# Splitting the last tile's gate, square and transpose chain into two parts at the kernel's tail

A Trainium2 kernel in raw Bass, reviewed for correctness before it was run.

## The reference

~~~python
import numpy as np
import jax
import jax.numpy as jnp
def _softmax(x, axis=-1):
    return jax.nn.softmax(x, axis=axis)
def _gelu(x):
    return jax.nn.gelu(x, approximate=True)
def _silu(x):
    return jax.nn.silu(x)
def _sigmoid(x):
    return jax.nn.sigmoid(x)
def _layernorm(x, axis=-1, eps=1e-05):
    m = jnp.mean(x, axis=axis, keepdims=True)
    v = jnp.var(x, axis=axis, keepdims=True)
    return (x - m) / jnp.sqrt(v + eps)
def _scatter_add(tgt, idx, src, axis=0):
    return tgt.at[idx].add(src)
def _segment_sum(src, seg, n):
    return jax.ops.segment_sum(src, seg, n)
kernel_name = 'mk_prb_d1_jaxref_r8_69f707'
def setup_inputs(seed: int=0):
    np.random.seed(seed)
    _w = jnp.asarray
    def _L0_attn_setup():
        import jax, jax.numpy as jnp
        import numpy as np
        B, S, D = (8, 256, 128)
        EPS = 1e-07
        def _loc_weights(steps):
            idx = jnp.arange(steps)
            location = jnp.abs(idx[None, :] - idx[:, None]).astype(jnp.float32)
            lw = 1.0 / (location + EPS) * (location != 0).astype(jnp.float32)
            return lw
        key = jax.random.key(seed)
        kx, kw = jax.random.split(key)
        x = jax.random.normal(kx, (B, S, D), dtype=jnp.float32)
        limit = float(np.sqrt(6.0 / (D + D)))
        W = jax.random.uniform(kw, (D, D), dtype=jnp.float32, minval=-limit, maxval=limit)
        b = jnp.zeros((D,), dtype=jnp.float32)
        return {'x': x, 'W': W, 'b': b}
    _L0_attn_in = _L0_attn_setup()
    def _L0_ffn_setup():
        import jax, jax.numpy as jnp
        import numpy as np
        BS, SLEN, DIM = (1, 256, 128)
        NUM_EXPERTS, TOP_K = (8, 2)
        HID = 176
        def _masked_grouped_mm(x, w, onehot):
            g = jnp.einsum('tk,gnk->tgn', x, w, preferred_element_type=jnp.float32)
            return jnp.einsum('tgn,tg->tn', g, onehot)
        def moe_forward(x, gate_w, expert_bias, w_up, w_down, shared_w_up, shared_w_down):
            bs, slen, dim = x.shape
            xf = x.reshape(-1, dim)
            scores = jax.nn.sigmoid((xf @ gate_w.T).astype(jnp.float32))
            biased = scores + expert_bias
            _, sel = jax.lax.top_k(biased, TOP_K)
            top_scores = jnp.take_along_axis(scores, sel, axis=-1)
            flat_sel = sel.reshape(-1)
            counts = jnp.bincount(flat_sel, length=NUM_EXPERTS)
            order = jnp.argsort(flat_sel, stable=True)
            scores_sorted = top_scores.reshape(-1)[order]
            token_ids = order // TOP_K
            routed_in = (xf[token_ids] * scores_sorted[:, None]).astype(x.dtype)
            seg = jnp.repeat(jnp.arange(NUM_EXPERTS), counts, total_repeat_length=flat_sel.shape[0])
            onehot = jax.nn.one_hot(seg, NUM_EXPERTS, dtype=jnp.float32)
            h = _masked_grouped_mm(routed_in.astype(jnp.bfloat16), w_up.astype(jnp.bfloat16), onehot)
            h = jnp.square(jax.nn.relu(h.astype(jnp.bfloat16)))
            routed_out = _masked_grouped_mm(h.astype(jnp.bfloat16), w_down.astype(jnp.bfloat16), onehot)
            routed_out = routed_out.astype(jnp.bfloat16).astype(x.dtype)
            hs = jnp.square(jax.nn.relu(xf @ shared_w_up.T))
            shared_out = hs @ shared_w_down.T
            combined = jnp.zeros((flat_sel.shape[0], dim), routed_out.dtype).at[order].set(routed_out)
            out = combined.reshape(-1, TOP_K, dim).sum(axis=1) + shared_out
            return out.reshape(bs, slen, dim)
        key = jax.random.key(seed)
        k = jax.random.split(key, 6)
        s = 0.02
        return {'x': jax.random.normal(k[0], (BS, SLEN, DIM), jnp.float32), 'gate_w': jax.random.normal(k[1], (NUM_EXPERTS, DIM), jnp.float32) * s, 'expert_bias': jnp.zeros((NUM_EXPERTS,), jnp.float32), 'w_up': jax.random.normal(k[2], (NUM_EXPERTS, HID, DIM), jnp.float32) * s, 'w_down': jax.random.normal(k[3], (NUM_EXPERTS, DIM, HID), jnp.float32) * s, 'shared_w_up': jax.random.normal(k[4], (HID, DIM), jnp.float32) * s, 'shared_w_down': jax.random.normal(k[5], (DIM, HID), jnp.float32) * s}
    _L0_ffn_in = _L0_ffn_setup()
    _d = {'L0_attn_x': _L0_attn_in['x'], 'L0_attn_W': _L0_attn_in['W'], 'L0_attn_b': _L0_attn_in['b'], 'L0_ffn_gate_w': _L0_ffn_in['gate_w'], 'L0_ffn_expert_bias': _L0_ffn_in['expert_bias'], 'L0_ffn_w_up': _L0_ffn_in['w_up'], 'L0_ffn_w_down': _L0_ffn_in['w_down'], 'L0_ffn_shared_w_up': _L0_ffn_in['shared_w_up'], 'L0_ffn_shared_w_down': _L0_ffn_in['shared_w_down']}
    _x0 = _d['L0_attn_x']
    _d['L0_attn_x'] = jax.random.normal(jax.random.fold_in(jax.random.key(seed), 1), (16, 256, 128), dtype=_x0.dtype)
    del _x0
    return _d
def reference(L0_attn_x, L0_attn_W, L0_attn_b, L0_ffn_gate_w, L0_ffn_expert_bias, L0_ffn_w_up, L0_ffn_w_down, L0_ffn_shared_w_up, L0_ffn_shared_w_down):
    def _L0_attn_ref(x, W, b):
        import jax, jax.numpy as jnp
        import numpy as np
        B, S, D = (8, 256, 128)
        EPS = 1e-07
        def _loc_weights(steps):
            idx = jnp.arange(steps)
            location = jnp.abs(idx[None, :] - idx[:, None]).astype(jnp.float32)
            lw = 1.0 / (location + EPS) * (location != 0).astype(jnp.float32)
            return lw
        steps = x.shape[1]
        x_tran = jnp.matmul(x, W) + b
        weights = jnp.einsum('bsd,btd->bst', x_tran, x)
        lw = _loc_weights(steps)
        weights = jnp.exp(jnp.tanh(weights * lw))
        off_diag = 1.0 - jnp.eye(steps, dtype=weights.dtype)
        weights = weights * off_diag
        weights = weights / (jnp.sum(weights, axis=-1, keepdims=True) + EPS)
        return jnp.matmul(weights, x)
    def _L0_ffn_ref(x, gate_w, expert_bias, w_up, w_down, shared_w_up, shared_w_down):
        import jax, jax.numpy as jnp
        import numpy as np
        BS, SLEN, DIM = (1, 256, 128)
        NUM_EXPERTS, TOP_K = (8, 2)
        HID = 176
        def _masked_grouped_mm(x, w, onehot):
            g = jnp.einsum('tk,gnk->tgn', x, w, preferred_element_type=jnp.float32)
            return jnp.einsum('tgn,tg->tn', g, onehot)
        def moe_forward(x, gate_w, expert_bias, w_up, w_down, shared_w_up, shared_w_down):
            bs, slen, dim = x.shape
            xf = x.reshape(-1, dim)
            scores = jax.nn.sigmoid((xf @ gate_w.T).astype(jnp.float32))
            biased = scores + expert_bias
            _, sel = jax.lax.top_k(biased, TOP_K)
            top_scores = jnp.take_along_axis(scores, sel, axis=-1)
            flat_sel = sel.reshape(-1)
            counts = jnp.bincount(flat_sel, length=NUM_EXPERTS)
            order = jnp.argsort(flat_sel, stable=True)
            scores_sorted = top_scores.reshape(-1)[order]
            token_ids = order // TOP_K
            routed_in = (xf[token_ids] * scores_sorted[:, None]).astype(x.dtype)
            seg = jnp.repeat(jnp.arange(NUM_EXPERTS), counts, total_repeat_length=flat_sel.shape[0])
            onehot = jax.nn.one_hot(seg, NUM_EXPERTS, dtype=jnp.float32)
            h = _masked_grouped_mm(routed_in.astype(jnp.bfloat16), w_up.astype(jnp.bfloat16), onehot)
            h = jnp.square(jax.nn.relu(h.astype(jnp.bfloat16)))
            routed_out = _masked_grouped_mm(h.astype(jnp.bfloat16), w_down.astype(jnp.bfloat16), onehot)
            routed_out = routed_out.astype(jnp.bfloat16).astype(x.dtype)
            hs = jnp.square(jax.nn.relu(xf @ shared_w_up.T))
            shared_out = hs @ shared_w_down.T
            combined = jnp.zeros((flat_sel.shape[0], dim), routed_out.dtype).at[order].set(routed_out)
            out = combined.reshape(-1, TOP_K, dim).sum(axis=1) + shared_out
            return out.reshape(bs, slen, dim)
        return moe_forward(x, gate_w, expert_bias, w_up, w_down, shared_w_up, shared_w_down)
    x = L0_attn_x
    xn = _layernorm(x, axis=-1)
    x = x + _L0_attn_ref(xn, L0_attn_W, L0_attn_b) + _L0_ffn_ref(xn, L0_ffn_gate_w, L0_ffn_expert_bias, L0_ffn_w_up, L0_ffn_w_down, L0_ffn_shared_w_up, L0_ffn_shared_w_down)
    return x
_drawn_inputs = setup_inputs
def setup_inputs(seed=0):
    import zlib
    import numpy as np
    out = dict(_drawn_inputs(seed))
    spreads = {'L0_attn_b': (0.0, 0.8), 'L0_ffn_expert_bias': (0.0, 0.8)}
    factors = {'L0_ffn_gate_w': 8.0,
     'L0_ffn_w_up': 8.0,
     'L0_ffn_w_down': 8.0,
     'L0_ffn_shared_w_up': 3.717,
     'L0_ffn_shared_w_down': 3.457}
    for name, (base, spread) in spreads.items():
        noise = np.random.default_rng([zlib.crc32(name.encode()), seed]).standard_normal(out[name].shape)
        drawn = base * np.exp(spread * noise) if base else spread * noise
        out[name] = jnp.asarray(drawn.astype(out[name].dtype))
    for name, factor in factors.items():
        out[name] = (out[name] * factor).astype(out[name].dtype)
    return out
~~~

## The kernel before

This version passed the check below.

~~~python
from contextlib import ExitStack
import concourse.bass as bass
from concourse import mybir
ALU = mybir.AluOpType
ACT = mybir.ActivationFunctionType
F32 = mybir.dt.float32
BF16 = mybir.dt.bfloat16
I32 = mybir.dt.int32
U32 = mybir.dt.uint32
P = 128
D = 128
S = 256
E = 8
HID = 176
TAIL = HID - P
NH = E * HID
KT = NH // P
Q = 2
TILES = 4
CH = TILES * P
LN_EPS = 1e-5
ATT_EPS = 1e-7
W_AT, GATE_AT, B_AT, EB_AT, EARLY = 0, D, D + 32, D + 33, D + 33 + E
SUP_AT, SDOWN_AT, STAIL_AT, LATE = 0, 192, 192 + D, 192 + D + D
def moe_attention_kernel(nc, x, early, late, up, down, out):
    NCH = x.shape[0]
    with ExitStack() as ctx:
        def sb(name, shape, dt=F32):
            return ctx.enter_context(nc.sbuf_tensor(name, shape, dt))
        def ps(name, shape, dt=F32):
            return ctx.enter_context(nc.psum_tensor(name, shape, dt))
        def sem(name):
            return ctx.enter_context(nc.semaphore(name))
        early_sb = sb("early_sb", [P, EARLY])
        late_sb = sb("late_sb", [P, LATE])
        up_raw = sb("up_raw", [P, NH])
        down_raw = sb("down_raw", [P, KT, D])
        upT = sb("upT", [P, NH], BF16)
        downT = sb("downT", [P, KT, D], BF16)
        W_sb = early_sb[:, W_AT:W_AT + D]
        gateT = early_sb[:, GATE_AT:GATE_AT + 32]
        b_sb = early_sb[:, B_AT:B_AT + 1]
        ebias = early_sb[:, EB_AT:EB_AT + E]
        supT = late_sb[:, SUP_AT:SUP_AT + 192]
        sdown_main = late_sb[:, SDOWN_AT:SDOWN_AT + D]
        sdown_tail = late_sb[:, STAIL_AT:STAIL_AT + D]
        ident = sb("ident", [P, P])
        dist_i = sb("dist_i", [P, 3 * P], I32)
        dist = sb("dist", [P, 3 * P])
        inv_dist = sb("inv_dist", [P, 3 * P])
        decay = sb("decay", [P, 4 * P])
        iota_i = sb("iota_i", [P, E], I32)
        iota_e = sb("iota_e", [P, E])
        minus_half = sb("minus_half", [P, TILES])
        x_sb = sb("x_sb", [P, NCH, TILES, D])
        stats = sb("stats", [P, TILES, 6])
        meanvar = sb("meanvar", [P, 2, TILES, 2])
        var_eps = sb("var_eps", [P, TILES])
        rstd = sb("rstd", [P, 2, TILES])
        xn = sb("xn", [P, NCH, TILES, D + 2])
        xnT = sb("xnT", [P, 4, CH])
        xnTb = sb("xnTb", [P, 4, CH], BF16)
        projT = sb("projT", [P, 2, CH])
        weighted = sb("weighted", [P, 2, Q, 2 * S])
        probs = sb("probs", [P, 2, Q, 2 * S])
        rowsum = sb("rowsum", [P, Q, 2])
        rownorm = sb("rownorm", [P, Q, 2])
        resid = sb("resid", [P, 2, TILES, D])
        final = sb("final", [P, NCH, TILES, D])
        expneg = sb("expneg", [P, P])
        onep = sb("onep", [P, TILES, E])
        scores = sb("scores", [P, TILES, E])
        biased = sb("biased", [P, TILES, E])
        top8 = sb("top8", [P, TILES, E])
        top8_at = sb("top8_at", [P, TILES, E], U32)
        match = sb("match", [P, 2, TILES, E])
        chosen = sb("chosen", [P, TILES, E])
        gates = sb("gates", [P, 2, TILES, E])
        gated = sb("gated", [P, TILES, NH], BF16)
        hidden = sb("hidden", [P, TILES, NH], BF16)
        hiddenT = sb("hiddenT", [P, 2, TILES, KT, P], BF16)
        srelu = sb("srelu", [P, 2, CH + S])
        shidden = sb("shidden", [P, 2, CH + S])
        h_ps = ps("h_ps", [P, 3 * CH])
        dots_ps = ps("dots", [P, CH])
        small = ps("small", [P, CH])
        side = ps("side", [P, CH])
        out_ps = ps("out_ps", [P, 2 * CH])
        x_loaded = [sem(f"x_loaded{c}") for c in range(NCH)]
        early_loaded, late_loaded = sem("early_loaded"), sem("late_loaded")
        up_loaded, down_loaded = sem("up_loaded"), sem("down_loaded")
        up_cast, down_cast = sem("up_cast"), sem("down_cast")
        ident_step, ident_made = sem("ident_step"), sem("ident_made")
        iotas_made, ones_set, halves_set = sem("iotas_made"), sem("ones_set"), sem("halves_set")
        iota_e_made, decay_step, inverse_made, decay_made = (
            sem("iota_e_made"), sem("decay_step"), sem("inverse_made"), sem("decay_made"))
        stats_step, stats_ready, rstd_step, rstd_ready, xn_ready = (
            sem("stats_step"), sem("stats_ready"), sem("rstd_step"), sem("rstd_ready"), sem("xn_ready"))
        first_xn_ready, match_ready, gate_step = sem("first_xn_ready"), sem("match_ready"), sem("gate_step")
        xT_made, xT_taken, xTb_ready = sem("xT_made"), sem("xT_taken"), sem("xTb_ready")
        logits_made, logits_taken = sem("logits_made"), sem("logits_taken")
        expT_made, expT_taken = sem("expT_made"), sem("expT_taken")
        proj_made, proj_taken = sem("proj_made"), sem("proj_taken")
        dots_made, dots_taken = sem("dots_made"), sem("dots_taken")
        tanh_done, exp_done, masked = sem("tanh_done"), sem("exp_done"), sem("masked")
        attn_made, attn_step, attn_taken = sem("attn_made"), sem("attn_step"), sem("attn_taken")
        topk_step, gates_ready = sem("topk_step"), sem("gates_ready")
        h_made, h_taken, squared = sem("h_made"), sem("h_taken"), sem("squared")
        hT_loaded = [[sem(f"hT_loaded{par}{t}") for t in range(TILES)] for par in range(2)]
        sup_made, sup_taken, sup_squared = sem("sup_made"), sem("sup_taken"), sem("sup_squared")
        out_made, final_ready, stored = sem("out_made"), sem("final_ready"), sem("stored")
        WARM = 12
        def wait(engine, s, value):
            if value > 0:
                engine.wait_ge(s, value)
        def proj_bank(c):
            return small if c else side
        LAST = NCH - 1
        def shared_bank(c):
            if c == 0:
                return out_ps[:, 0:CH]
            return (small if c == LAST else side)[:, :]
        def dots_bank(c, q):
            return out_ps[:, CH:2 * CH] if c == 0 and q == 1 else dots_ps[:, :]
        def out_bank(c, h):
            if c < LAST:
                return out_ps[:, h * CH:h * CH + 2 * P]
            return (dots_ps if h else small)[:, 0:2 * P]
        def out_at(c, t):
            return out_bank(c, t // 2)[:, (t % 2) * P:(t % 2 + 1) * P]
        def hT_count(c):
            return 16 * (c // 2 + 1)
        block = ctx.enter_context(nc.Block())
        @block.sync
        def _(sp):
            def load_x(c):
                sp.dma_start(x_sb[:, c, :, :].rearrange("p t d -> p (t d)"), x[c, :, :]).then_inc(x_loaded[c], 16)
            def turn(c, t):
                sp.wait_ge(squared, TILES * c + t + 1)
                wait(sp, out_made, TILES * (c - 2) + t + 1)
                sp.dma_start_transpose(hiddenT[:, c % 2, t, :, :], hidden[:, t, :]).then_inc(hT_loaded[c % 2][t], 16)
            def store_last(h):
                sp.wait_ge(final_ready, LAST + h + 1)
                sp.dma_start(out[LAST, :, 2 * h * D:(2 * h + 2) * D],
                             final[:, LAST, 2 * h:2 * h + 2, :].rearrange("p t d -> p (t d)")).then_inc(stored, 16)
            def store(c):
                sp.wait_ge(final_ready, c + 1)
                sp.dma_start(out[c, :, :], final[:, c, :, :].rearrange("p t d -> p (t d)")).then_inc(stored, 16)
            sp.dma_start(x_sb[:, 0, 0:2, :].rearrange("p t d -> p (t d)"), x[0, :, 0:2 * D]).then_inc(x_loaded[0], 16)
            load_x(1)
            sp.dma_start(late_sb[:, :], late).then_inc(late_loaded, 16)
            for c in range(2, NCH):
                load_x(c)
            for k in range(1, NCH):
                turn(k - 1, 0)
                turn(k - 1, 1)
                turn(k - 1, 2)
                if k >= 2:
                    store(k - 2)
                turn(k - 1, 3)
            for t in range(TILES):
                turn(LAST, t)
            store(LAST - 1)
            store_last(0)
            store_last(1)
            sp.wait_ge(stored, 16 * (NCH + 1))
        @block.gpsimd
        def _(pool):
            g = nc.gpsimd
            g.iota(dist_i[:, 0:2 * P], pattern=[[1, 2 * P]], base=0, channel_multiplier=-1).then_inc(iotas_made, 1)
            g.iota(dist_i[:, 2 * P:3 * P], pattern=[[1, P]], base=-P, channel_multiplier=-1).then_inc(iotas_made, 1)
            g.memset(ident[:, :], 0.0).then_inc(ident_step, 1)
            pool.wait_ge(ident_step, 1)
            g.affine_select(out=ident[:, :], in_=ident[:, :], compare_op=ALU.not_equal, fill=1.0, base=0,
                            pattern=[[-1, P]], channel_multiplier=1).then_inc(ident_made, 1)
            g.memset(minus_half[:, :], -0.5).then_inc(halves_set, 1)
            g.iota(iota_i[:, :], pattern=[[1, E]], base=0, channel_multiplier=0).then_inc(iotas_made, 1)
            def rsqrt(c):
                wait(pool, rstd_ready, c)
                pool.wait_ge(stats_ready, c + 1)
                g.tensor_scalar(var_eps[:, :], meanvar[:, c % 2, :, 1], LN_EPS, None, ALU.add).then_inc(rstd_step, 1)
                pool.wait_ge(rstd_step, c + 1)
                if c == 0:
                    pool.wait_ge(halves_set, 1)
                if c == 2:
                    pool.wait_ge(first_xn_ready, TILES)
                g.tensor_tensor(rstd[:, c % 2, :], var_eps[:, :], minus_half[:, :], ALU.pow).then_inc(rstd_ready, 1)
            def normalize(c, at=0, to=TILES):
                pool.wait_ge(rstd_ready, c + 1)
                for t in range(at, to):
                    g.tensor_scalar(xn[:, c, t, 0:D], x_sb[:, c, t, :], meanvar[:, c % 2, t, 0:1],
                                    rstd[:, c % 2, t:t + 1], ALU.subtract, ALU.mult).then_inc(xn_ready, 1)
            def make_gates(c):
                pool.wait_ge(match_ready, c + 1)
                g.tensor_tensor(chosen[:, :, :], match[:, 0, :, :], match[:, 1, :, :], ALU.add).then_inc(gate_step, 1)
                pool.wait_ge(gate_step, c + 1)
                wait(pool, h_taken, TILES * (c - 1))
                g.tensor_tensor(gates[:, c % 2, :, :], chosen[:, :, :], scores[:, :, :], ALU.mult
                                ).then_inc(gates_ready, 1)
            def finish_decay():
                pool.wait_ge(inverse_made, 3)
                for at in (3, 0):
                    g.affine_select(out=decay[:, at * P:(at + 1) * P], in_=decay[:, 0:P],
                                    compare_op=ALU.not_equal, fill=0.0, base=0, pattern=[[-1, P]],
                                    channel_multiplier=1).then_inc(decay_made, 1)
            def narrow(c):
                pool.wait_ge(xT_taken, c + 1)
                wait(pool, h_made, TILES * (c - 3))
                g.tensor_copy(xnTb[:, c % 4, :], xnT[:, c % 4, :]).then_inc(xTb_ready, 1)
            def mask(c, q):
                pool.wait_ge(exp_done, Q * c + q + 1)
                own = probs[:, c % 2, q, :].rearrange("p (n s) -> p n s", s=P)[:, 0:4:3, :]
                g.affine_select(out=own, in_=own, compare_op=ALU.not_equal, fill=0.0, base=0,
                                pattern=[[0, 2], [-1, P]], channel_multiplier=1).then_inc(masked, 1)
            def square_shared(c, part):
                pool.wait_ge(sup_taken, 2 * c + part + 1)
                wait(pool, out_made, TILES * (c - 1))
                cols = slice(0, CH) if part == 0 else slice(CH, CH + S)
                g.tensor_tensor(shidden[:, c % 2, cols], srelu[:, c % 2, cols], srelu[:, c % 2, cols], ALU.mult
                                ).then_inc(sup_squared, 1)
            def cast_down():
                pool.wait_ge(down_loaded, 16)
                g.tensor_copy(downT[:, :, :], down_raw[:, :, :]).then_inc(down_cast, 1)
            rsqrt(0)
            g.memset(xn[:, :, :, D:D + 2], 1.0).then_inc(ones_set, 1)
            narrow(0)
            rsqrt(1)
            finish_decay()
            normalize(1, 0, 2)
            make_gates(0)
            normalize(1, 2, TILES)
            for k in range(0, NCH + 1):
                f, c, n = k, k - 1, k + 2
                if c >= 0:
                    if k + 1 < NCH:
                        rsqrt(k + 1)
                        normalize(k + 1)
                    square_shared(c, 0)
                if 1 <= f < NCH:
                    make_gates(f)
                if f < NCH:
                    mask(f, 0)
                if c >= 0:
                    square_shared(c, 1)
                if f < NCH:
                    mask(f, 1)
                if k == 0:
                    cast_down()
                if k + 1 < NCH:
                    narrow(k + 1)
        @block.scalar
        def _(act):
            a = nc.scalar
            act.dma_start(x_sb[:, 0, 2:4, :].rearrange("p t d -> p (t d)"), x[0, :, 2 * D:4 * D]).then_inc(x_loaded[0], 16)
            act.dma_start(early_sb[:, :], early).then_inc(early_loaded, 16)
            act.dma_start(up_raw[:, :], up).then_inc(up_loaded, 16)
            act.dma_start(down_raw[:, :, :].rearrange("p k d -> p (k d)"), down).then_inc(down_loaded, 16)
            def cast_up():
                act.wait_ge(up_loaded, 16)
                a.activation(upT[:, :], up_raw[:, :], ACT.Copy).then_inc(up_cast, 1)
            def take_xT(c):
                act.wait_ge(xT_made, c + 1)
                wait(act, sup_made, 2 * (c - 3))
                wait(act, dots_made, Q * (c - 3))
                wait(act, xTb_ready, c - 3)
                a.activation(xnT[:, c % 4, :], small[:, :], ACT.Copy).then_inc(xT_taken, 1)
            def exp_logits(c):
                act.wait_ge(logits_made, c + 1)
                wait(act, expT_made, c)
                a.activation(expneg[:, :], small[:, 0:P], ACT.Exp, scale=-1.0).then_inc(logits_taken, 1)
            def take_proj(c):
                act.wait_ge(proj_made, c + 1)
                wait(act, dots_made, Q * (c - 1))
                a.activation(projT[:, c % 2, :], proj_bank(c)[:, :], ACT.Identity, bias=b_sb).then_inc(proj_taken, 1)
            def take_tanh(c, q):
                act.wait_ge(dots_taken, Q * c + q + 1)
                a.activation(weighted[:, c % 2, q, :], weighted[:, c % 2, q, :], ACT.Tanh).then_inc(tanh_done, 1)
            def take_exp(c, q):
                act.wait_ge(tanh_done, Q * c + q + 1)
                wait(act, attn_made, Q * (c - 2) + q + 1)
                a.activation(probs[:, c % 2, q, :], weighted[:, c % 2, q, :], ACT.Exp).then_inc(exp_done, 1)
            def relu_shared(c, part):
                act.wait_ge(sup_made, 2 * c + part + 1)
                wait(act, sup_squared, 2 * (c - 1))
                n = CH if part == 0 else S
                a.activation(srelu[:, c % 2, part * CH:part * CH + n], shared_bank(c)[:, 0:n], ACT.Relu).then_inc(sup_taken, 1)
            def square(c, t):
                act.wait_ge(h_taken, TILES * c + t + 1)
                if c >= 1:
                    act.wait_ge(hT_loaded[(c - 1) % 2][t], hT_count(c - 1))
                a.activation(hidden[:, t, :], gated[:, t, :], ACT.Square).then_inc(squared, 1)
            take_xT(0)
            exp_logits(0)
            act.wait_ge(early_loaded, 16)
            take_proj(0)
            cast_up()
            for k in range(0, NCH):
                f, c = k, k - 1
                if f >= 1:
                    exp_logits(f)
                    square(c, 0)
                    square(c, 1)
                    take_proj(f)
                if f >= 2:
                    relu_shared(c, 0)
                if f >= 1:
                    square(c, 2)
                take_tanh(f, 0)
                take_exp(f, 0)
                if f == 0:
                    relu_shared(0, 0)
                if f >= 2:
                    relu_shared(c, 1)
                if f + 1 < NCH:
                    take_xT(f + 1)
                if f >= 1:
                    square(c, 3)
                take_tanh(f, 1)
                take_exp(f, 1)
                if f == 0:
                    relu_shared(0, 1)
            relu_shared(NCH - 1, 0)
            square(NCH - 1, 0)
            square(NCH - 1, 1)
            relu_shared(NCH - 1, 1)
            square(NCH - 1, 2)
            square(NCH - 1, 3)
        @block.vector
        def _(dve):
            v = nc.vector
            def decay_distance():
                dve.wait_ge(iotas_made, 2)
                v.scalar_tensor_tensor(out=dist[:, :], in0=dist_i[:, :], scalar=-1.0, in1=dist_i[:, :],
                                       op0=ALU.mult, op1=ALU.max).then_inc(decay_step, 1)
                dve.wait_ge(decay_step, 1)
                v.tensor_scalar(inv_dist[:, :], dist[:, :], ATT_EPS, None, ALU.add).then_inc(decay_step, 1)
                dve.wait_ge(decay_step, 2)
            def decay_inverse(at, to):
                v.reciprocal(decay[:, at * P:to * P], inv_dist[:, at * P:to * P]).then_inc(inverse_made, 1)
            def expert_numbers():
                dve.wait_ge(iotas_made, 3)
                v.tensor_copy(iota_e[:, :], iota_i[:, :]).then_inc(iota_e_made, 1)
            def norm_stats(c):
                dve.wait_ge(x_loaded[c], 32 if c == 0 else 16)
                for t in range(TILES):
                    v.bn_stats(stats[:, t, :], x_sb[:, c, t, :]).then_inc(stats_step, 1)
                dve.wait_ge(stats_step, TILES * (c + 1))
                for t in range(TILES):
                    last = v.bn_aggr(meanvar[:, c % 2, t, :], stats[:, t, :])
                last.then_inc(stats_ready, 1)
            def normalize_first():
                dve.wait_ge(rstd_ready, 1)
                for t in range(TILES):
                    v.tensor_scalar(xn[:, 0, t, 0:D], x_sb[:, 0, t, :], meanvar[:, 0, t, 0:1],
                                    rstd[:, 0, t:t + 1], ALU.subtract, ALU.mult).then_inc(first_xn_ready, 1)
            K = 10
            def then(c, k):
                dve.wait_ge(topk_step, K * c + k)
            def route_scores(c):
                dve.wait_ge(expT_made, c + 1)
                v.tensor_scalar(onep[:, :, :], small[:, 0:P].rearrange("p (t e) -> p t e", t=TILES)[:, :, 0:E],
                                1.0, None, ALU.add).then_inc(expT_taken, 1)
                dve.wait_ge(expT_taken, c + 1)
                wait(dve, gates_ready, c)
                v.reciprocal(scores[:, :, :], onep[:, :, :]).then_inc(topk_step, 1)
                if c == 0:
                    dve.wait_ge(early_loaded, 16)
                then(c, 1)
                bias = ebias.rearrange("p (a e) -> p a e", a=1).to_broadcast([P, TILES, E])
                v.tensor_tensor(biased[:, :, :], scores[:, :, :], bias, ALU.add).then_inc(topk_step, 1)
            def route_top(c):
                then(c, 2)
                for t in range(TILES):
                    v.max(top8[:, t, :], biased[:, t, :]).then_inc(topk_step, 1)
            def route_index(c):
                then(c, 6)
                for t in range(TILES):
                    v.max_index(top8_at[:, t, :], top8[:, t, :], biased[:, t, :]).then_inc(topk_step, 1)
            def route_match(c):
                if c == 0:
                    dve.wait_ge(iota_e_made, 1)
                then(c, 10)
                wait(dve, gate_step, c)
                experts = iota_e[:, :].rearrange("p (t e) -> p t e", t=1).to_broadcast([P, TILES, E])
                for j in range(2):
                    last = v.tensor_tensor(match[:, j, :, :], experts,
                                           top8_at[:, :, j:j + 1].to_broadcast([P, TILES, E]), ALU.is_equal)
                last.then_inc(match_ready, 1)
            def weigh(c, q):
                if c == 0 and q == 0:
                    dve.wait_ge(decay_made, 2)
                dve.wait_ge(dots_made, Q * c + q + 1)
                wait(dve, exp_done, Q * (c - 2) + q + 1)
                v.tensor_tensor(weighted[:, c % 2, q, :], dots_bank(c, q), decay[:, :], ALU.mult
                                ).then_inc(dots_taken, 1)
            def gate(c, t):
                dve.wait_ge(h_made, TILES * c + t + 1)
                if t == 0:
                    dve.wait_ge(gates_ready, c + 1)
                wait(dve, squared, TILES * (c - 1) + t + 1)
                share = gates[:, c % 2, t, :].rearrange("p (e a) -> p e a", a=1).to_broadcast([P, E, HID])
                v.scalar_tensor_tensor(out=gated[:, t, :].rearrange("p (e h) -> p e h", e=E),
                                       in0=h_ps[:, 0:NH].rearrange("p (e h) -> p e h", e=E), scalar=0.0, in1=share,
                                       op0=ALU.max, op1=ALU.mult).then_inc(h_taken, 1)
            def attend(c, q):
                dve.wait_ge(attn_made, Q * c + q + 1)
                sums = side[:, 0:2 * (D + 1)].rearrange("p (t n) -> p t n", t=2)[:, :, D]
                v.tensor_scalar(rowsum[:, q, :], sums, ATT_EPS, None, ALU.add).then_inc(attn_step, 1)
                dve.wait_ge(attn_step, 2 * (Q * c + q) + 1)
                v.reciprocal(rownorm[:, q, :], rowsum[:, q, :]).then_inc(attn_step, 1)
                dve.wait_ge(attn_step, 2 * (Q * c + q) + 2)
                for t in range(2):
                    last = v.scalar_tensor_tensor(
                        out=resid[:, c % 2, 2 * q + t, :], in0=side[:, t * (D + 1):t * (D + 1) + D],
                        scalar=rownorm[:, q, t:t + 1], in1=x_sb[:, c, 2 * q + t, :],
                        op0=ALU.mult, op1=ALU.add)
                last.then_inc(attn_taken, 1)
            def finish_last(h):
                dve.wait_ge(out_made, TILES * LAST + 2 * h + 2)
                dve.wait_ge(attn_taken, Q * NCH)
                v.tensor_tensor(final[:, LAST, 2 * h:2 * h + 2, :],
                                out_bank(LAST, h).rearrange("p (t d) -> p t d", t=2),
                                resid[:, LAST % 2, 2 * h:2 * h + 2, :], ALU.add).then_inc(final_ready, 1)
            def finish(c):
                dve.wait_ge(out_made, TILES * (c + 1))
                dve.wait_ge(attn_taken, Q * (c + 1))
                v.tensor_tensor(final[:, c, :, :].rearrange("p (h t) d -> p h (t d)", h=2),
                                out_ps[:, :].rearrange("p (h n) -> p h n", h=2)[:, :, 0:2 * P],
                                resid[:, c % 2, :, :].rearrange("p (h t) d -> p h (t d)", h=2), ALU.add
                                ).then_inc(final_ready, 1)
            decay_distance()
            decay_inverse(0, 1)
            norm_stats(0)
            decay_inverse(1, 2)
            normalize_first()
            norm_stats(1)
            decay_inverse(2, 3)
            expert_numbers()
            for k in range(0, NCH):
                f, c, o, g = k, k - 1, k - 2, k + 1
                mid = c >= 0
                if c >= 1:
                    gate(c, 0)
                if 2 <= g < NCH:
                    norm_stats(g)
                if mid:
                    attend(c, 0)
                if c >= 1:
                    gate(c, 1)
                route_scores(f)
                if mid:
                    attend(c, 1)
                route_top(f)
                if mid:
                    gate(c, 2)
                route_index(f)
                route_match(f)
                weigh(f, 0)
                if mid:
                    gate(c, 3)
                if f == 0:
                    gate(0, 0)
                weigh(f, 1)
                if f == 0:
                    gate(0, 1)
                if o >= 0:
                    finish(o)
            gate(LAST, 0)
            attend(LAST, 0)
            gate(LAST, 1)
            gate(LAST, 2)
            attend(LAST, 1)
            gate(LAST, 3)
            finish(LAST - 1)
            finish_last(0)
            finish_last(1)
        @block.tensor
        def _(pe):
            t_ = nc.tensor
            def transpose_x(c):
                if c == 0:
                    pe.wait_ge(ident_made, 1)
                wait(pe, expT_taken if c == 1 else proj_taken, c)
                for t in range(TILES):
                    if c == 0:
                        pe.wait_ge(first_xn_ready, t + 1)
                    else:
                        pe.wait_ge(xn_ready, TILES * (c - 1) + t + 1)
                    last = t_.transpose(small[:, t * P:(t + 1) * P], xn[:, c, t, 0:D], ident[:, :])
                last.then_inc(xT_made, 1)
            def logits(c):
                if c == 0:
                    pe.wait_ge(early_loaded, 16)
                pe.wait_ge(xT_taken, c + 1)
                for t in range(TILES):
                    last = t_.matmul(small[32 * t:32 * t + 32, 0:P], gateT, xnT[:, c % 4, t * P:(t + 1) * P],
                                     start=True, stop=True)
                last.then_inc(logits_made, 1)
            def transpose_exp(c):
                pe.wait_ge(logits_taken, c + 1)
                t_.transpose(small[:, 0:P], expneg[:, :], ident[:, :]).then_inc(expT_made, 1)
            def project(c):
                if c > 0:
                    pe.wait_ge(expT_taken, c + 1)
                t_.matmul(proj_bank(c)[:, :], W_sb, xnT[:, c % 4, :], start=True, stop=True).then_inc(proj_made, 1)
            def dots(c, q):
                pe.wait_ge(proj_taken, c + 1)
                if c > 0 or q == 0:
                    wait(pe, dots_taken, Q * c + q)
                for k in range(2):
                    at = q * S + k * P
                    last = t_.matmul(dots_bank(c, q)[:, k * S:(k + 1) * S], xnT[:, c % 4, at:at + P],
                                     projT[:, c % 2, q * S:(q + 1) * S], start=True, stop=True)
                last.then_inc(dots_made, 1)
            def attend(c, q):
                pe.wait_ge(masked, Q * c + q + 1)
                if c == 0 and q == 0:
                    pe.wait_ge(ones_set, 1)
                if q == 0:
                    if c == 1:
                        pe.wait_ge(attn_taken, Q)
                    else:
                        pe.wait_ge(sup_taken if c else proj_taken, 2 * c if c else 1)
                else:
                    pe.wait_ge(attn_taken, Q * c + 1)
                for t in range(2):
                    for k in range(2):
                        last = t_.matmul(side[:, t * (D + 1):(t + 1) * (D + 1)],
                                         probs[:, c % 2, q, k * S + t * P:k * S + (t + 1) * P],
                                         xn[:, c, 2 * q + k, 0:D + 1], start=(k == 0), stop=(k == 1))
                last.then_inc(attn_made, 1)
            def shared_main(c):
                if c == 0:
                    pe.wait_ge(late_loaded, 16)
                if c == LAST:
                    pe.wait_ge(proj_taken, c + 1)
                elif c > 0:
                    pe.wait_ge(attn_taken, Q * (c + 1))
                t_.matmul(shared_bank(c), supT[:, 0:P], xnT[:, c % 4, :], start=True, stop=True).then_inc(sup_made, 1)
            def shared_tail(c):
                pe.wait_ge(sup_taken, 2 * c + 1)
                for h in range(2):
                    last = t_.matmul(shared_bank(c)[64 * h:64 * h + 64, 0:S], supT[:, P:P + 64],
                                     xnT[:, c % 4, h * S:(h + 1) * S], start=True, stop=True)
                last.then_inc(sup_made, 1)
            def up_tile(c, t):
                if c == 0 and t == 0:
                    pe.wait_ge(up_cast, 1)
                if t == 0:
                    pe.wait_ge(xTb_ready, c + 1)
                wait(pe, h_taken, TILES * c + t)
                for at in range(0, NH, CH):
                    to = min(at + CH, NH)
                    last = t_.matmul(h_ps[:, at:to], xnTb[:, c % 4, t * P:(t + 1) * P], upT[:, at:to],
                                     start=True, stop=True)
                last.then_inc(h_made, 1)
            def shared_down(c):
                pe.wait_ge(sup_squared, 2 * (c + 1))
                if c < LAST:
                    wait(pe, final_ready, c)
                    wait(pe, dots_taken, Q if c == 0 else 0)
                else:
                    pe.wait_ge(dots_taken, Q * (c + 1))
                    pe.wait_ge(proj_taken, c + 1)
                for i in range(2):
                    for h in range(2):
                        rows = slice(64 * h, 64 * h + 64)
                        t_.matmul(out_at(c, 2 * h + i), shidden[rows, c % 2, CH + i * P:CH + (i + 1) * P],
                                  sdown_tail[rows, :], start=(i == 0), stop=False, skip_group_check=True)
                for t in range(TILES):
                    t_.matmul(out_at(c, t), shidden[:, c % 2, t * P:(t + 1) * P], sdown_main,
                              start=False, stop=False, skip_group_check=True)
            def down_tile(c, t):
                if c == 0 and t == 0:
                    pe.wait_ge(down_cast, 1)
                pe.wait_ge(hT_loaded[c % 2][t], hT_count(c))
                for j in range(KT):
                    last = t_.matmul(out_at(c, t), hiddenT[:, c % 2, t, j, :], downT[:, j, :],
                                     start=False, stop=(j == KT - 1), skip_group_check=True)
                last.then_inc(out_made, 1)
            def warm_up():
                pe.wait_ge(ident_made, 1)
                for _ in range(WARM):
                    t_.matmul(out_ps[:, 0:P], ident[:, :], ident[:, :], start=True, stop=True)
            warm_up()
            transpose_x(0)
            logits(0)
            project(0)
            transpose_exp(0)
            dots(0, 0)
            dots(0, 1)
            up_tile(0, 0)
            shared_main(0)
            up_tile(0, 1)
            transpose_x(1)
            for k in range(1, NCH):
                f, c, o = k, k - 1, k - 2
                back = o >= 0
                if c >= 1:
                    up_tile(c, 0)
                attend(c, 0)
                logits(f)
                if back:
                    shared_down(o)
                if c == 0:
                    shared_tail(0)
                else:
                    up_tile(c, 1)
                if back:
                    down_tile(o, 0)
                transpose_exp(f)
                attend(c, 1)
                if back:
                    down_tile(o, 1)
                up_tile(c, 2)
                project(f)
                if c >= 1:
                    shared_main(c)
                dots(f, 0)
                up_tile(c, 3)
                if back:
                    down_tile(o, 2)
                if c >= 1:
                    shared_tail(c)
                if f + 1 < NCH:
                    transpose_x(f + 1)
                dots(f, 1)
                if back:
                    down_tile(o, 3)
            c, o = LAST, LAST - 1
            up_tile(c, 0)
            shared_main(c)
            attend(c, 0)
            up_tile(c, 1)
            shared_down(o)
            shared_tail(c)
            up_tile(c, 2)
            attend(c, 1)
            down_tile(o, 0)
            up_tile(c, 3)
            for t in range(1, TILES):
                down_tile(o, t)
            shared_down(c)
            for t in range(TILES):
                down_tile(c, t)
def kernel(**inputs):
    import numpy as _np
    import concourse.bacc as _bacc
    from concourse import mybir as _mybir
    from concourse.bass_utils import run_bass_kernel_spmd as _run
    get = {n: _np.asarray(a) for n, a in inputs.items()}
    f32 = _np.float32
    x = get["L0_attn_x"]
    NB = x.shape[0]
    NCH = NB // Q
    x_in = x.reshape(NCH, Q, 2, P, D).transpose(0, 3, 1, 2, 4).reshape(NCH, P, TILES * D)
    early = _np.zeros((P, EARLY), f32)
    early[:, W_AT:W_AT + D] = get["L0_attn_W"]
    early[:, GATE_AT:GATE_AT + E] = get["L0_ffn_gate_w"].T
    early[:, B_AT] = get["L0_attn_b"]
    early[:, EB_AT:EB_AT + E] = get["L0_ffn_expert_bias"][None, :]
    late = _np.zeros((P, LATE), f32)
    late[:, SUP_AT:SUP_AT + HID] = get["L0_ffn_shared_w_up"].T
    sdown = get["L0_ffn_shared_w_down"].T
    late[:, SDOWN_AT:SDOWN_AT + D] = sdown[0:P]
    late[0:TAIL, STAIL_AT:STAIL_AT + D] = sdown[P:HID]
    late[64:64 + TAIL, STAIL_AT:STAIL_AT + D] = sdown[P:HID]
    up = get["L0_ffn_w_up"].reshape(NH, D).T
    down = get["L0_ffn_w_down"].transpose(0, 2, 1).reshape(KT, P, D).transpose(1, 0, 2).reshape(P, KT * D)
    nc = _bacc.Bacc("TRN2", target_bir_lowering=False, num_devices=1)
    arrays, args = {}, []
    for name, a in (("x", x_in), ("early", early), ("late", late), ("up", up), ("down", down)):
        a = _np.ascontiguousarray(a)
        arrays[f"in_{name}"] = a
        args.append(nc.dram_tensor(f"in_{name}", a.shape, _mybir.dt.from_np(a.dtype), kind="ExternalInput").ap())
    args.append(nc.dram_tensor("out_y", (NCH, P, TILES * D), _mybir.dt.float32, kind="ExternalOutput").ap())
    moe_attention_kernel(nc, *args)
    r = _run(nc, [arrays], core_ids=[0])
    y = r.results[0]["out_y"].reshape(NCH, P, Q, 2, D).transpose(0, 2, 3, 1, 4)
    return _np.ascontiguousarray(y.reshape(NB, S, D))
~~~

## The change

The end of the kernel is a serial chain for the last token tile: gate on VectorE, square on ScalarE, transpose by DMA, then the down matmuls on TensorE. The change cuts that chain in two so its stages overlap. VectorE and ScalarE work on four experts (704 columns) at a time, and the transpose is issued as five blocks of 128 columns and then the other six. TensorE starts on the first five blocks while the rest are still being squared and transposed.

~~~diff
--- before.py
+++ after.py
@@ -105,12 +105,15 @@
         tanh_done, exp_done, masked = sem("tanh_done"), sem("exp_done"), sem("masked")
         attn_made, attn_step, attn_taken = sem("attn_made"), sem("attn_step"), sem("attn_taken")
         topk_step, gates_ready = sem("topk_step"), sem("gates_ready")
         h_made, h_taken, squared = sem("h_made"), sem("h_taken"), sem("squared")
+        half_taken, half_squared, rest_turned = sem("half_taken"), sem("half_squared"), sem("rest_turned")
         hT_loaded = [[sem(f"hT_loaded{par}{t}") for t in range(TILES)] for par in range(2)]
         sup_made, sup_taken, sup_squared = sem("sup_made"), sem("sup_taken"), sem("sup_squared")
         out_made, final_ready, stored = sem("out_made"), sem("final_ready"), sem("stored")
         WARM = 12
+        HALF = NH // 2
+        CUT = 5
         def wait(engine, s, value):
             if value > 0:
                 engine.wait_ge(s, value)
         def proj_bank(c):
@@ -138,8 +141,16 @@
             def turn(c, t):
                 sp.wait_ge(squared, TILES * c + t + 1)
                 wait(sp, out_made, TILES * (c - 2) + t + 1)
                 sp.dma_start_transpose(hiddenT[:, c % 2, t, :, :], hidden[:, t, :]).then_inc(hT_loaded[c % 2][t], 16)
+            def turn_last():
+                par, t = LAST % 2, TILES - 1
+                sp.wait_ge(half_squared, 1)
+                sp.wait_ge(out_made, TILES * (LAST - 1))
+                sp.dma_start_transpose(hiddenT[:, par, t, 0:CUT, :], hidden[:, t, 0:CUT * P]).then_inc(hT_loaded[par][t], 16)
+                sp.wait_ge(squared, TILES * NCH)
+                sp.dma_start_transpose(hiddenT[:, par, t, CUT:KT, :], hidden[:, t, CUT * P:NH]
+                                       ).then_inc(rest_turned, 16)
             def store_last(h):
                 sp.wait_ge(final_ready, LAST + h + 1)
                 sp.dma_start(out[LAST, :, 2 * h * D:(2 * h + 2) * D],
                              final[:, LAST, 2 * h:2 * h + 2, :].rearrange("p t d -> p (t d)")).then_inc(stored, 16)
@@ -157,10 +168,11 @@
                 turn(k - 1, 2)
                 if k >= 2:
                     store(k - 2)
                 turn(k - 1, 3)
-            for t in range(TILES):
+            for t in range(TILES - 1):
                 turn(LAST, t)
+            turn_last()
             store(LAST - 1)
             store_last(0)
             store_last(1)
             sp.wait_ge(stored, 16 * (NCH + 1))
@@ -283,8 +295,15 @@
                 act.wait_ge(sup_made, 2 * c + part + 1)
                 wait(act, sup_squared, 2 * (c - 1))
                 n = CH if part == 0 else S
                 a.activation(srelu[:, c % 2, part * CH:part * CH + n], shared_bank(c)[:, 0:n], ACT.Relu).then_inc(sup_taken, 1)
+            def square_last():
+                par, t = LAST % 2, TILES - 1
+                act.wait_ge(hT_loaded[1 - par][t], hT_count(LAST - 1))
+                act.wait_ge(half_taken, 1)
+                a.activation(hidden[:, t, 0:HALF], gated[:, t, 0:HALF], ACT.Square).then_inc(half_squared, 1)
+                act.wait_ge(h_taken, TILES * NCH)
+                a.activation(hidden[:, t, HALF:NH], gated[:, t, HALF:NH], ACT.Square).then_inc(squared, 1)
             def square(c, t):
                 act.wait_ge(h_taken, TILES * c + t + 1)
                 if c >= 1:
                     act.wait_ge(hT_loaded[(c - 1) % 2][t], hT_count(c - 1))
@@ -323,9 +342,9 @@
             square(NCH - 1, 0)
             square(NCH - 1, 1)
             relu_shared(NCH - 1, 1)
             square(NCH - 1, 2)
-            square(NCH - 1, 3)
+            square_last()
         @block.vector
         def _(dve):
             v = nc.vector
             def decay_distance():
@@ -401,8 +420,20 @@
                 share = gates[:, c % 2, t, :].rearrange("p (e a) -> p e a", a=1).to_broadcast([P, E, HID])
                 v.scalar_tensor_tensor(out=gated[:, t, :].rearrange("p (e h) -> p e h", e=E),
                                        in0=h_ps[:, 0:NH].rearrange("p (e h) -> p e h", e=E), scalar=0.0, in1=share,
                                        op0=ALU.max, op1=ALU.mult).then_inc(h_taken, 1)
+            def gate_last():
+                t = TILES - 1
+                dve.wait_ge(h_made, TILES * NCH)
+                dve.wait_ge(squared, TILES * LAST)
+                for half in range(2):
+                    cols = slice(half * HALF, (half + 1) * HALF)
+                    share = gates[:, LAST % 2, t, half * E // 2:(half + 1) * E // 2].rearrange(
+                        "p (e a) -> p e a", a=1).to_broadcast([P, E // 2, HID])
+                    v.scalar_tensor_tensor(out=gated[:, t, cols].rearrange("p (e h) -> p e h", e=E // 2),
+                                           in0=h_ps[:, cols].rearrange("p (e h) -> p e h", e=E // 2), scalar=0.0,
+                                           in1=share, op0=ALU.max, op1=ALU.mult
+                                           ).then_inc(h_taken if half else half_taken, 1)
             def attend(c, q):
                 dve.wait_ge(attn_made, Q * c + q + 1)
                 sums = side[:, 0:2 * (D + 1)].rearrange("p (t n) -> p t n", t=2)[:, :, D]
                 v.tensor_scalar(rowsum[:, q, :], sums, ATT_EPS, None, ALU.add).then_inc(attn_step, 1)
@@ -469,9 +500,9 @@
             attend(LAST, 0)
             gate(LAST, 1)
             gate(LAST, 2)
             attend(LAST, 1)
-            gate(LAST, 3)
+            gate_last()
             finish(LAST - 1)
             finish_last(0)
             finish_last(1)
         @block.tensor
@@ -574,8 +605,10 @@
                 if c == 0 and t == 0:
                     pe.wait_ge(down_cast, 1)
                 pe.wait_ge(hT_loaded[c % 2][t], hT_count(c))
                 for j in range(KT):
+                    if c == LAST and t == TILES - 1 and j == CUT:
+                        pe.wait_ge(rest_turned, 16)
                     last = t_.matmul(out_at(c, t), hiddenT[:, c % 2, t, j, :], downT[:, j, :],
                                      start=False, stop=(j == KT - 1), skip_group_check=True)
                 last.then_inc(out_made, 1)
             def warm_up():
~~~

## The check

The check is the build for the chip, then a run in the instruction-level simulator with its race detector on. The run must end, and the outputs must be finite and agree with the reference within bounds. The ways it can end:

A. it passes
B. a data race: two accesses to the same memory (SBUF, PSUM or DRAM) that nothing orders, a PSUM bank conflict among them
C. a semaphore race: a wait that different increments can meet, or an increment or clear that is not ordered with a wait and can change what the wait sees
D. deadlock or hang: instructions wait on each other for ever, whether the build finds the cycle, the simulator stops, or the run times out
E. NaN or inf turns up in an output or on the way
F. wrong values: finite, but they differ from the reference by more than the check allows
G. a read of memory that was never written or still holds another tile's data, or an access out of bounds
H. the build refuses the kernel: no space, an operand or instruction that the hardware rules do not allow, or a check of the builder such as low-precision accumulation
I. the chip stops the program with an error

## The review, before the run

The constants are `NH` = 1408, `KT` = 11, `HALF` = 704, `CUT` = 5, `NCH` = 8 and `LAST` = 7. Only chunk 7, tile 3 takes the new path.

**`hidden`, ScalarE to DMA.** This is the first suspicion, because the two splits fall at different columns. The first transpose reads `hidden[:, t, 0:CUT * P]`, columns 0 to 640. It runs behind `half_squared`, which covers columns 0 to 704, so all of its source is written.
- The second transpose reads 640 to 1408. Columns 640 to 704 come from the first square, whose semaphore SP has already waited on. The rest is covered by `sp.wait_ge(squared, TILES * NCH)`.
- The second square writes 704 to 1408 while the first transpose may still be reading 0 to 640. The two ranges do not overlap.

**`hidden`, reuse.** `square_last` waits for `hT_loaded[1 - par][t]` with par = 1, that is `hT_loaded[0][3]` at `hT_count(6)` = 64. `square(7, 3)` used exactly that wait. Both squares follow it.

**`gated`.** `gate_last` waits `squared >= 28`, and the old formula gives 4·6+3+1 = 28. ScalarE reads 0 to 704 behind `half_taken` while VectorE writes 704 to 1408, so they are disjoint. The second square waits `h_taken >= 32`.

**`h_ps`.** Both halves read after `h_made >= 32`, which is `up_tile(7, 3)`. No later matmul writes these banks. Each half crosses a bank boundary, but the old single instruction already read all three banks.

**`hiddenT`.** SP waits `out_made >= 24` before the first transpose, as the old 4·5+4 did. Program order on SP carries that wait to the second. That frees the slot last read by `down_tile(5, 3)`.
- On TensorE, blocks 0 to 4 follow `hT_loaded[1][3] >= 64`. Block 5 onward follows `pe.wait_ge(rest_turned, 16)`, placed before the matmul with j = 5.
- The second DMA writes blocks 5 to 10 while TensorE reads 0 to 4, again disjoint.

**Semaphore totals.**
- `hT_loaded[1][3]` is raised by chunks 1, 3, 5 and 7: 64, matching `hT_count(7)`. The second transpose does not raise it, so the two in-flight DMAs cannot fill one another's count.
- `rest_turned` gets 16 from one DMA.
- `h_taken` gets 31 plus the second half: 32. The first half raises only `half_taken`.
- `squared` gets 31 plus the second half: 32. The first half raises only `half_squared`.
- `stored` is unchanged at nine stores.

**Deadlock.** The new edges run VectorE to ScalarE to SP to TensorE. `gate_last` needs `up_tile(7, 3)`, which TensorE issues before any chunk-7 down matmul. SP blocks in `turn_last` before `store(LAST - 1)`, and nothing upstream needs that store. The mid-group wait on TensorE depends on SP and ScalarE work that does not depend on `down_tile(7, 3)`.

**Accumulation.** The wait between blocks 4 and 5 does not change `start` or `stop`. No other group opens in that bank in between, so the partial sum stays valid.

**Shapes and operand rules.** `half * E // 2` gives 0 and 4, and the upper bounds are 4 and 8. Four experts of 176 make 704, so the rearranges and broadcasts fit. The transposes are [128, 640] into [128, 5, 128] and [128, 768] into [128, 6, 128], in bf16. The split is at byte 1280, a multiple of 32. The Trainium skill's DMA page asks for HWDGE issue, an SBUF destination, a 2-byte dtype, partitions in multiples of 16 and 32-byte alignment; all hold. Both transposes go out on SP, so there is still one transposing stream.

**Numerics.** The same elementwise operations run on the same elements, and the down matmuls accumulate in the same order.

**Least trusted place.** The mismatch between 640 and 704 deserves the least trust. It is safe only because `CUT * P` is below `HALF` and the second transpose waits for both squares. The builder's acceptance of the five- and six-block transposes is the other point that reading cannot fully settle; the accepted eleven-block form makes a refusal unlikely.

Chances: A 94%, B 2%, C 0.5%, D 0.5%, E 0.3%, F 0.7%, G 0.5%, H 1.3%, I 0.2%.

Forecast: A

## The result

The version passed the check. It also gave the right result on a Trainium2 chip.

## An earlier try

An earlier version of this change failed with a semaphore race:

~~~text
SemaphoreRace: PE (I-2193) waits for semaphore $162 hT_loaded13 >= 64, which can be met by SP (I-160) (incremented it to 64) and also by SP (I-162) (incremented it to 80): on hardware the wait may pass after either.
~~~

From that version to this one:

~~~diff
--- before.py
+++ after.py
@@ -106,7 +106,7 @@
         attn_made, attn_step, attn_taken = sem("attn_made"), sem("attn_step"), sem("attn_taken")
         topk_step, gates_ready = sem("topk_step"), sem("gates_ready")
         h_made, h_taken, squared = sem("h_made"), sem("h_taken"), sem("squared")
-        half_taken, half_squared = sem("half_taken"), sem("half_squared")
+        half_taken, half_squared, rest_turned = sem("half_taken"), sem("half_squared"), sem("rest_turned")
         hT_loaded = [[sem(f"hT_loaded{par}{t}") for t in range(TILES)] for par in range(2)]
         sup_made, sup_taken, sup_squared = sem("sup_made"), sem("sup_taken"), sem("sup_squared")
         out_made, final_ready, stored = sem("out_made"), sem("final_ready"), sem("stored")
@@ -149,7 +149,7 @@
                 sp.dma_start_transpose(hiddenT[:, par, t, 0:CUT, :], hidden[:, t, 0:CUT * P]).then_inc(hT_loaded[par][t], 16)
                 sp.wait_ge(squared, TILES * NCH)
                 sp.dma_start_transpose(hiddenT[:, par, t, CUT:KT, :], hidden[:, t, CUT * P:NH]
-                                       ).then_inc(hT_loaded[par][t], 16)
+                                       ).then_inc(rest_turned, 16)
             def store_last(h):
                 sp.wait_ge(final_ready, LAST + h + 1)
                 sp.dma_start(out[LAST, :, 2 * h * D:(2 * h + 2) * D],
@@ -607,7 +607,7 @@
                 pe.wait_ge(hT_loaded[c % 2][t], hT_count(c))
                 for j in range(KT):
                     if c == LAST and t == TILES - 1 and j == CUT:
-                        pe.wait_ge(hT_loaded[c % 2][t], hT_count(c) + 16)
+                        pe.wait_ge(rest_turned, 16)
                     last = t_.matmul(out_at(c, t), hiddenT[:, c % 2, t, j, :], downT[:, j, :],
                                      start=False, stop=(j == KT - 1), skip_group_check=True)
                 last.then_inc(out_made, 1)
~~~

## Which parts matter

Each of these was run through the same check:

- the change without its part at lines 287 to 327 (from `def square(c, t):`) of the kernel before: deadlocked ("DeadlockException: Deadlock detected! / simulate(): machine quiescent with 27 timeline(s) still parked — deadlock: /   core 0 I-1240: parked on SemWait { wait: SyncWait { sync_type: semaphore, id: 167, ant_name: Some("out_made"), wait_mode: sem_ge_imm, wait_value: Some(32), wait_reg: None }, receive_overhead_ns: 11 }")

## Why

**The two transposes and TensorE.** This place failed in the earlier try. There both transposes raised `hT_loaded[par][t]`, here `hT_loaded[1][3]`. Chunks 1, 3 and 5 bring it to 48, so the first transpose takes it to 64 and the second to 80.

TensorE waits for 64 in `pe.wait_ge(hT_loaded[c % 2][t], hT_count(c))`. SP issues the second transpose after `sp.wait_ge(squared, TILES * NCH)`, which says nothing about the first transpose having landed. The tool reported that the wait at 64 "can be met by SP (I-160) (incremented it to 64) and also by SP (I-162) (incremented it to 80)".

The Trainium skill's DMA page gives the mechanism. One DMA's 16 counts come from engines that finish independently, so a later DMA's early counts can fill an earlier DMA's total. TensorE could then read blocks 0 to 4 before they had landed.

The passing version gives the second transpose `rest_turned`. It has one increment of 16 and one wait, `pe.wait_ge(rest_turned, 16)`, placed before block 5. The only code differences between the two versions are this semaphore's declaration, its increment and its wait, so they decide the race.

**Why `hT_loaded` may still be shared across chunks.** Chunks 5 and 7 raise the same semaphore, but SP first waits `sp.wait_ge(out_made, TILES * (LAST - 1))`, that is 24. TensorE reaches 24 only at the end of `down_tile(5, 3)`, which has already passed its wait at 48. The increments to 64 therefore cannot meet that wait. ScalarE also waits at 48, in `square(6, 3)`, ahead of the square that raises `half_squared`, and SP waits for `half_squared` before the first transpose.

**`hidden`: two cuts at different columns.** The squares split at `HALF` = 704 and the transposes at `CUT * P` = 640. The first transpose reads 0 to 640, all written before `half_squared`. The second reads 640 to 1408 after `squared` reaches 32. Meanwhile the second square writes 704 to 1408, clear of the first transpose. With `CUT = 6` the first transpose would read up to 768, and nothing would order columns 704 to 768 with the second square (not run).

**`gated`.** `half_taken` covers columns 0 to 704, and `h_taken` at 32 covers the rest. VectorE writes the upper half while ScalarE reads the lower, and the two ranges do not overlap. The first half raises only `half_taken`, so `h_taken` still ends at 32.

**The ScalarE part is required.** Without lines 287 to 327, ScalarE ends with `square(NCH - 1, 3)`, which raises `squared` but never `half_squared`. The code then gives this order:
- SP passes `turn(LAST, t)` for tiles 0 to 2 and stops at `sp.wait_ge(half_squared, 1)`, ahead of the first partial transpose.
- `hT_loaded[1][3]` stays at 48, so TensorE stops at the head of its last call, `down_tile(LAST, 3)`, which wants 64. By then `out_made` is 31.
- VectorE passes `finish(LAST - 1)` at 28 and `finish_last(0)` at 30, then parks in `finish_last(1)`, whose wait is 4·7 + 2 + 2 = 32.

The printed wait, `out_made` at 32, matches that last step, and no other wait on `out_made` in the code asks for 32. The waits on SP and TensorE are read from the code; the quoted message names one of 27 parked timelines. This is a missing increment, not a cycle.

**Accumulation.** TensorE issues no other matmul between blocks 4 and 5, and the `start` and `stop` flags are unchanged.

**Not settled.** No run removed the `rest_turned` wait alone, changed `CUT`, or left out the VectorE or SP part. Nothing shown says how much time the split saves.

## On a chip

The simulator pass leaves open how the 16 DMA engines' counts interleave in real time, which the Trainium skill's DMA page describes as independent completions. The reported chip run gave the right result, which agrees with one semaphore per transpose but is one result, not every timing.

## The review in hindsight

The forecast was right. The step that mattered most was this line: "The second transpose does not raise it, so the two in-flight DMAs cannot fill one another's count." The earlier try shows that this exact property separated failing from passing. The totals beside it, 64 for `hT_loaded[1][3]` and 16 for `rest_turned`, are the ones the code gives.

The deadlock paragraph named the chain from VectorE to ScalarE to SP to TensorE. The run with the ScalarE part left out broke that chain and hung.

One matter of weight: the review gave its least trust to the 640 and 704 cuts. The shared completion semaphore, which had really failed, got a single bullet. That bullet also did not say why the sharing between chunks 5 and 7 is safe, which rests on SP's waits on `out_made` at 24 and on `half_squared`.

## What to carry to other kernels

A wait for the first total on a shared semaphore can be met by increments of the second when the second DMA is ordered neither after that wait nor after the first DMA's completion, and the earlier try failed for exactly that. When a new wait is added on one engine, find the instruction on the other engine that raises it: with the ScalarE half left out, `half_squared` never rose and the program hung at a wait several engines downstream.
